# Fewer weight pieces split before the first batch of a cross-attention plus FFN kernel with staged high/low weights

A Trainium2 kernel in raw Bass, reviewed for correctness before it was run.

## The reference

~~~python
import numpy as np
import jax
import jax.numpy as jnp
def _softmax(x, axis=-1):
    return jax.nn.softmax(x, axis=axis)
def _gelu(x):
    return jax.nn.gelu(x, approximate=True)
def _silu(x):
    return jax.nn.silu(x)
def _sigmoid(x):
    return jax.nn.sigmoid(x)
def _layernorm(x, axis=-1, eps=1e-05):
    m = jnp.mean(x, axis=axis, keepdims=True)
    v = jnp.var(x, axis=axis, keepdims=True)
    return (x - m) / jnp.sqrt(v + eps)
def _scatter_add(tgt, idx, src, axis=0):
    return tgt.at[idx].add(src)
def _segment_sum(src, seg, n):
    return jax.ops.segment_sum(src, seg, n)
kernel_name = 'mk_xattn_ffn_d1_seqx_r4_acd5a2'
def setup_inputs(seed: int=0):
    np.random.seed(seed)
    _w = jnp.asarray
    def _rec_inputs():
        import jax
        import jax.numpy as jnp
        _rk = jax.random.key(seed)
        x = -0.0002928 + 1 * jax.random.normal(jax.random.fold_in(_rk, 1), (16, 256, 256), jnp.float32)
        _lenS = 256 - jax.random.randint(jax.random.fold_in(_rk, 7), (16,), 0, max(1, 256 // 4) + 1, jnp.int32)
        _lenS2 = 256 - jax.random.randint(jax.random.fold_in(_rk, 8), (16,), 0, max(1, 256 // 4) + 1, jnp.int32)
        _ctx_1024P = jax.random.normal(jax.random.fold_in(_rk, 11), (16, 16, 256), jnp.float32)
        _ctx_1024c = jax.random.dirichlet(jax.random.fold_in(_rk, 511), 0.3 * jnp.ones((16,), jnp.float32), (16, 256))
        _ctx_1024t = jnp.einsum('bsk,bkd->bsd', _ctx_1024c, _ctx_1024P)
        _ctx_1024t = _ctx_1024t * jax.lax.rsqrt(jnp.mean(jnp.square(_ctx_1024t)) + 1e-12) * 0.953939
        ctx_1024 = -1.39393e-06 + 0.999914 * (_ctx_1024t + 0.3 * jax.random.normal(jax.random.fold_in(_rk, 611), (16, 256, 256), jnp.float32))
        return (x, ctx_1024)
    x, ctx_1024 = _rec_inputs()
    def _L0_xattn_setup():
        import jax, jax.numpy as jnp
        import numpy as np
        import math
        EMBED_DIM = 256
        NUM_HEADS = 16
        HEAD_DIM = EMBED_DIM // NUM_HEADS
        BLOCK = 64
        SPARSITY = 0.05
        BATCH = 2
        SEQ = 512
        def _block_pattern(seq_len, block_size, sparsity_ratio, is_causal):
            nb = seq_len // block_size
            total = nb * nb
            keep = int(total * (1.0 - sparsity_ratio))
            idx = [(i, i) for i in range(nb)]
            band = max(1, int(math.sqrt(keep - nb) / 2))
            for i in range(nb):
                for o in range(1, band + 1):
                    if i + o < nb:
                        idx.append((i, i + o))
                        if not is_causal:
                            idx.append((i + o, i))
                    if not is_causal and i - o >= 0:
                        idx.append((i, i - o))
            for skip in (2, 4, 8, 16):
                if len(idx) >= keep:
                    break
                for i in range(0, nb - skip, skip):
                    if len(idx) < keep:
                        idx.append((i, i + skip))
                        if not is_causal and len(idx) < keep:
                            idx.append((i + skip, i))
            uniq = sorted(set(idx))
            if is_causal:
                uniq = [(r, c) for r, c in uniq if r >= c]
            uniq = uniq[:keep]
            rows = np.array([r for r, c in uniq], dtype=np.int32)
            cols = np.array([c for r, c in uniq], dtype=np.int32)
            return (rows, cols)
        ROWS, COLS = _block_pattern(SEQ, BLOCK, SPARSITY, is_causal=False)
        rng = jax.random.key(seed)
        ks = jax.random.split(rng, 7)
        wscale = EMBED_DIM ** (-0.5)
        return {'query': jax.random.normal(ks[0], (BATCH, SEQ, EMBED_DIM), jnp.float32), 'key': jax.random.normal(ks[1], (BATCH, SEQ, EMBED_DIM), jnp.float32), 'value': jax.random.normal(ks[2], (BATCH, SEQ, EMBED_DIM), jnp.float32), 'Wq': jax.random.normal(ks[3], (EMBED_DIM, EMBED_DIM), jnp.float32) * wscale, 'Wk': jax.random.normal(ks[4], (EMBED_DIM, EMBED_DIM), jnp.float32) * wscale, 'Wv': jax.random.normal(ks[5], (EMBED_DIM, EMBED_DIM), jnp.float32) * wscale, 'Wo': jax.random.normal(ks[6], (EMBED_DIM, EMBED_DIM), jnp.float32) * wscale}
    _L0_xattn_all = _L0_xattn_setup()
    _L0_xattn_in = {k: v for k, v in _L0_xattn_all.items() if k in ('Wq', 'Wk', 'Wv', 'Wo')}
    del _L0_xattn_all
    def _L0_ffn_setup():
        import jax, jax.numpy as jnp
        import numpy as np
        D_MODEL = 256
        HIDDEN = 1024
        N_ROUTING = 2
        key = jax.random.key(seed)
        ks = jax.random.split(key, 10)
        s = 0.02
        x = jax.random.normal(ks[0], (4, 1024, D_MODEL), dtype=jnp.float32)
        gate_w = jax.random.normal(ks[1], (N_ROUTING, D_MODEL), dtype=jnp.float32) * s
        w1 = jax.random.normal(ks[2], (N_ROUTING, D_MODEL, HIDDEN), dtype=jnp.float32) * s
        b1 = jax.random.normal(ks[3], (N_ROUTING, HIDDEN), dtype=jnp.float32) * s
        w2 = jax.random.normal(ks[4], (N_ROUTING, HIDDEN, D_MODEL), dtype=jnp.float32) * s
        b2 = jax.random.normal(ks[5], (N_ROUTING, D_MODEL), dtype=jnp.float32) * s
        sw1 = jax.random.normal(ks[6], (D_MODEL, HIDDEN), dtype=jnp.float32) * s
        sb1 = jax.random.normal(ks[7], (HIDDEN,), dtype=jnp.float32) * s
        sw2 = jax.random.normal(ks[8], (HIDDEN, D_MODEL), dtype=jnp.float32) * s
        sb2 = jax.random.normal(ks[9], (D_MODEL,), dtype=jnp.float32) * s
        return {'x': x, 'gate_w': gate_w, 'w1': w1, 'b1': b1, 'w2': w2, 'b2': b2, 'sw1': sw1, 'sb1': sb1, 'sw2': sw2, 'sb2': sb2}
    _L0_ffn_all = _L0_ffn_setup()
    _L0_ffn_in = {k: v for k, v in _L0_ffn_all.items() if k in ('gate_w', 'w1', 'b1', 'w2', 'b2', 'sw1', 'sb1', 'sw2', 'sb2')}
    del _L0_ffn_all
    return {'x': x, 'ctx_1024': ctx_1024, 'L0_xattn_Wq': _L0_xattn_in['Wq'], 'L0_xattn_Wk': _L0_xattn_in['Wk'], 'L0_xattn_Wv': _L0_xattn_in['Wv'], 'L0_xattn_Wo': _L0_xattn_in['Wo'], 'L0_ffn_gate_w': _L0_ffn_in['gate_w'], 'L0_ffn_w1': _L0_ffn_in['w1'], 'L0_ffn_b1': _L0_ffn_in['b1'], 'L0_ffn_w2': _L0_ffn_in['w2'], 'L0_ffn_b2': _L0_ffn_in['b2'], 'L0_ffn_sw1': _L0_ffn_in['sw1'], 'L0_ffn_sb1': _L0_ffn_in['sb1'], 'L0_ffn_sw2': _L0_ffn_in['sw2'], 'L0_ffn_sb2': _L0_ffn_in['sb2']}
def reference(x, ctx_1024, L0_xattn_Wq, L0_xattn_Wk, L0_xattn_Wv, L0_xattn_Wo, L0_ffn_gate_w, L0_ffn_w1, L0_ffn_b1, L0_ffn_w2, L0_ffn_b2, L0_ffn_sw1, L0_ffn_sb1, L0_ffn_sw2, L0_ffn_sb2):
    import jax
    import jax.numpy as jnp
    def _L0_xattn_ref(query, key, value, Wq, Wk, Wv, Wo):
        import jax, jax.numpy as jnp
        import numpy as np
        import math
        EMBED_DIM = 256
        NUM_HEADS = 16
        HEAD_DIM = EMBED_DIM // NUM_HEADS
        BLOCK = 64
        SPARSITY = 0.05
        BATCH = 2
        SEQ = 512
        def _block_pattern(seq_len, block_size, sparsity_ratio, is_causal):
            nb = seq_len // block_size
            total = nb * nb
            keep = int(total * (1.0 - sparsity_ratio))
            idx = [(i, i) for i in range(nb)]
            band = max(1, int(math.sqrt(keep - nb) / 2))
            for i in range(nb):
                for o in range(1, band + 1):
                    if i + o < nb:
                        idx.append((i, i + o))
                        if not is_causal:
                            idx.append((i + o, i))
                    if not is_causal and i - o >= 0:
                        idx.append((i, i - o))
            for skip in (2, 4, 8, 16):
                if len(idx) >= keep:
                    break
                for i in range(0, nb - skip, skip):
                    if len(idx) < keep:
                        idx.append((i, i + skip))
                        if not is_causal and len(idx) < keep:
                            idx.append((i + skip, i))
            uniq = sorted(set(idx))
            if is_causal:
                uniq = [(r, c) for r, c in uniq if r >= c]
            uniq = uniq[:keep]
            rows = np.array([r for r, c in uniq], dtype=np.int32)
            cols = np.array([c for r, c in uniq], dtype=np.int32)
            return (rows, cols)
        ROWS, COLS = _block_pattern(SEQ, BLOCK, SPARSITY, is_causal=False)
        B, S, E = query.shape
        nb = S // BLOCK
        scale = HEAD_DIM ** (-0.5)
        def proj_blocks(x, W):
            h = (x @ W.T).reshape(B, S, NUM_HEADS, HEAD_DIM).transpose(0, 2, 1, 3)
            return h.reshape(B, NUM_HEADS, nb, BLOCK, HEAD_DIM)
        qb = proj_blocks(query, Wq)
        kb = proj_blocks(key, Wk)
        vb = proj_blocks(value, Wv)
        rows = jnp.asarray(ROWS)
        cols = jnp.asarray(COLS)
        qg = qb[:, :, rows]
        kg = kb[:, :, cols]
        vg = vb[:, :, cols]
        scores = jnp.einsum('bhpqd,bhpkd->bhpqk', qg, kg) * scale
        attn = jax.nn.softmax(scores, axis=-1)
        ob = jnp.einsum('bhpqk,bhpkd->bhpqd', attn, vg)
        acc = jax.ops.segment_sum(ob.transpose(2, 0, 1, 3, 4), rows, num_segments=nb)
        out = acc.transpose(1, 2, 0, 3, 4).reshape(B, NUM_HEADS, S, HEAD_DIM)
        out = out.transpose(0, 2, 1, 3).reshape(B, S, E)
        return out @ Wo.T
    def _L0_ffn_ref(x, gate_w, w1, b1, w2, b2, sw1, sb1, sw2, sb2):
        import jax, jax.numpy as jnp
        import numpy as np
        D_MODEL = 256
        HIDDEN = 1024
        N_ROUTING = 2
        B, S, D = x.shape
        xf = x.reshape(-1, D)
        gate_scores = xf @ gate_w.T
        gate_probs = jax.nn.softmax(gate_scores, axis=-1)
        top1 = jnp.argmax(gate_probs, axis=-1)
        one_hot = jax.nn.one_hot(top1, N_ROUTING, dtype=xf.dtype)
        masked = xf[None, :, :] * one_hot.T[:, :, None]
        h = jax.nn.relu(jnp.einsum('end,edh->enh', masked, w1) + b1[:, None, :])
        expert_out = jnp.einsum('enh,ehd->end', h, w2) + b2[:, None, :]
        routing_output = expert_out.sum(axis=0)
        shared = jax.nn.relu(xf @ sw1 + sb1) @ sw2 + sb2
        return (routing_output + shared).reshape(B, S, D)
    x = x + _L0_xattn_ref(_layernorm(x, axis=-1), ctx_1024, ctx_1024, L0_xattn_Wq, L0_xattn_Wk, L0_xattn_Wv, L0_xattn_Wo)
    x = x + _L0_ffn_ref(_layernorm(x, axis=-1), L0_ffn_gate_w, L0_ffn_w1, L0_ffn_b1, L0_ffn_w2, L0_ffn_b2, L0_ffn_sw1, L0_ffn_sb1, L0_ffn_sw2, L0_ffn_sb2)
    return x
_drawn_inputs = setup_inputs
def setup_inputs(seed=0):
    import zlib
    import numpy as np
    out = dict(_drawn_inputs(seed))
    spreads = {}
    factors = {'L0_ffn_b1': 8.0, 'L0_ffn_b2': 6.892, 'L0_ffn_sb1': 23.105, 'L0_ffn_sb2': 8.0}
    for name, (base, spread) in spreads.items():
        noise = np.random.default_rng([zlib.crc32(name.encode()), seed]).standard_normal(out[name].shape)
        drawn = base * np.exp(spread * noise) if base else spread * noise
        out[name] = jnp.asarray(drawn.astype(out[name].dtype))
    for name, factor in factors.items():
        out[name] = (out[name] * factor).astype(out[name].dtype)
    return out
~~~

## The kernel before

This version passed the check below.

Parts that the change does not touch are left out, as marked.

~~~python
from contextlib import ExitStack
import concourse.bass as bass
from concourse import mybir
ALU = mybir.AluOpType
ACT = mybir.ActivationFunctionType
AX_X = mybir.AxisListType.X
F32 = mybir.dt.float32
F32R = mybir.dt.float32r
BF16 = mybir.dt.bfloat16
P = 128
BATCH, SEQ, D = 16, 256, 256
HEADS, HD = 16, 16
PAIRS = HEADS // 2
BLOCK = 64
NBLK = SEQ // BLOCK
HIDDEN = 1024
EXPERTS = 3
DC = D // P
TT = SEQ // P
HT = HIDDEN // P
UNITS = EXPERTS * HT // 2
PAIR_UP = {0: 6, 3: 7, 6: 8}
PAIR_DOWN = {1: 5, 4: 6, 7: 7}
SCORE_STEPS = ((0,), (1, 2, 3), (4, 5, 6), (7, 8), (9, 10, 11), (12, 13), (14, 15))
EARLY_PIECES = 4
EPS = 1e-5
QSCALE = HD ** -0.5
SHIFT_ROW = 96
SROWS = 16
S_JOBS = [("s", j) for j in range(PAIRS * TT)]
ST_JOBS = [("st", j) for j in range(HEADS)]
NEXT_JOBS = [("xT", 0), ("k", 0), ("q", 0), ("v", 0)]
CYCLE = (S_JOBS + [("mT", 0)] + NEXT_JOBS[:3] + ST_JOBS
         + [("at", 0), ("wo", 0), ("x2T", 0), NEXT_JOBS[3], ("mk", 0)])
WORK_BANKS = 3
PROJ_ORDER = (1, 0, 2, 3)
STAGES, LATE_STAGES = 7, 3
SLOTS = [n % STAGES for n in range(2 * STAGES)] + [n % LATE_STAGES for n in range(10)]
BANK = {job: n % WORK_BANKS for n, job in enumerate(CYCLE)}
BANK["mk", 0] = WORK_BANKS - 1
EVACUATED = {"s": ("max_done", PAIRS * TT), "st": ("exp_done", HEADS), "mT": ("m_lo", 1), "at": ("at_lo", 1),
             "wo": ("x1_done", 1), "xT": ("xT_lo", 1), "q": ("q_lo", 1), "k": ("k_lo", 1), "v": ("v_copied", 1),
             "x2T": ("x2_lo", 1), "mk": ("mask_copied", 1)}
SEMS = (
    "ident_loaded indicator_loaded consts_loaded proj_loaded0 proj_loaded1 proj_loaded2 proj_loaded3 "
    "stage_loaded0 stage_loaded1 stage_loaded2 stage_loaded3 stage_loaded4 stage_loaded5 stage_loaded6 x_loaded res_loaded ctx_loaded first_q_bounced first_k_bounced q_bounced k_bounced q_spread k_spread "
    "m_bounced shift_spread out_done "
    "xT_full q_full k_full v_full s_full mT_full st_full pv_done o_full at_full wo_full x2T_full mk_full "
    "hid_full w2_done "
    "proj_hi xT_hi q_hi k_hi c_hi v_copied mT_hi exp_done at_hi x2_hi mask_copied relu_done stage_hi "
    "bias_summed consts_made ln1_step ln2_step gate_step ln1_done xT_lo q_lo k_lo max_done m_lo inverted t_done at_lo x1_done ln2_done "
    "diag_done x2_lo y_done proj_lo stage_lo_dve "
    "zeroed stage_lo_pool x2_step x2_masked veps1_done veps2_done rstd1_done rstd2_done c_lo hl_done x1b_done"
).split()
def R(ap):
    return ap.bitcast(F32R)
def xattn_ffn(nc, x, ctxT, wT, w1, w2, b1, b2, gate_w, ident, indicator, blocksum, headsum, out):
    with ExitStack() as ctx:
        def sb(name, shape, dt=F32):
            return ctx.enter_context(nc.sbuf_tensor(name, shape, dt))
        def ps(name, shape):
            return ctx.enter_context(nc.psum_tensor(name, shape, F32))
        sem = {name: ctx.enter_context(nc.semaphore(name)) for name in SEMS}
        wp_hi, wp_lo = sb("wp_hi", [P, 4, DC, D]), sb("wp_lo", [P, 4, DC, D])
        w1_hi, w1_lo = sb("w1_hi", [P, EXPERTS, DC, HIDDEN]), sb("w1_lo", [P, EXPERTS, DC, HIDDEN])
        w2_hi, w2_lo = sb("w2_hi", [P, EXPERTS * HT, D]), sb("w2_lo", [P, EXPERTS * HT, D])
        id32, id16, ones16 = sb("id32", [P, P]), sb("id16", [P, P], BF16), sb("ones16", [P, P], BF16)
        bias1 = sb("bias1", [P, EXPERTS * HT])
        bias2 = sb("bias2", [P, D])
        gate = sb("gate", [P, 2, D])
        bsum, hsum = sb("bsum", [P, 32]), sb("hsum", [P, NBLK, 32])
        xin, x1, x1b = (sb(n, [P, TT, D]) for n in ("xin", "x1", "x1b"))
        xhat = sb("xhat", [P, TT, D])
        ctx_in = sb("ctx_in", [P, DC, SEQ])
        c_hi, c_lo = sb("c_hi_t", [P, DC, SEQ]), sb("c_lo_t", [P, DC, SEQ])
        a_hi, a_lo = sb("a_hi_t", [P, DC, SEQ]), sb("a_lo_t", [P, DC, SEQ])
        T = sb("T", [P, PAIRS, SEQ])
        qn = T[:, 0:4, :].rearrange("p (part c) t -> p part c t", part=2)
        kn = T[:, 4:8, :].rearrange("p (part c) t -> p part c t", part=2)
        QP, KP = sb("QP", [P, PAIRS, SEQ]), sb("KP", [P, PAIRS, 2, SEQ])
        V = sb("V", [P, TT, HEADS, 32])
        PT = sb("PT", [P, 4, TT, SEQ])
        nmax = sb("nmax", [P, TT, HEADS * NBLK])
        mT = sb("mT", [P, 2, P])
        X2 = sb("X2", [P, EXPERTS, 2, DC, SEQ])
        maskT = sb("maskT", [P, SEQ])
        diag = sb("diag", [P, TT, P], BF16)
        h32, hh, hl = (sb(n, [P, 2, 2, SEQ]) for n in ("h32", "hh", "hl"))
        stats, mv, rstd = sb("stats", [P, 2, TT, 6]), sb("mv", [P, 2, TT, 2]), sb("rstd", [P, 2, TT])
        veps, eps, power = sb("veps", [P, 2, TT]), sb("eps", [P, TT]), sb("power", [P, TT])
        pause = sb("pause", [1, 1])
        gsc, mask = sb("gsc", [P, 2, TT]), sb("mask", [P, TT])
        work = ps("work", [P, WORK_BANKS, 512])
        nd = ps("nd", [P, 2, 2, SEQ])
        hid, acc = ps("hid", [P, 2, 2, SEQ]), ps("acc", [P, TT, D])
        scratch_q = nc.dram_tensor("scratch_q", [2, D, SEQ], F32, kind="Internal").ap()
        scratch_k = nc.dram_tensor("scratch_k", [2, D, SEQ], F32, kind="Internal").ap()
        scratch_m = nc.dram_tensor("scratch_m", [2, HEADS * NBLK, SEQ], F32, kind="Internal").ap()
        def w1_piece(w, n):
            e, c, half = n // 4, n // 2 % 2, n % 2
            return w[:, e, c, 512 * half:512 * half + 512]
        def w2_piece(w, n):
            return w[:, 2 * n:2 * n + 2, :]
        pieces = [(w1_piece(w1, n), w1_piece(w1_hi, n), w1_piece(w1_lo, n)) for n in range(12)]
        pieces += [(w2_piece(w2, n), w2_piece(w2_hi, n), w2_piece(w2_lo, n)) for n in range(12)]
        def stage(n, like):
            s = (h32[:, 0], h32[:, 1], x1b[:, :, :], *(PT[:, k] for k in range(4)))[SLOTS[n]]
            s = s.rearrange("p a t -> p (a t)")
            return s.rearrange("p (a b) -> p a b", a=2) if len(like.shape) == 3 else s
        def loaded(n):
            return sem[f"stage_loaded{SLOTS[n]}"], 16 * SLOTS[:n + 1].count(SLOTS[n])
        def by_vector(n):
            return n % 2 == 1 and n < 2 * STAGES
        def low_done(n):
            return (sem["stage_lo_dve" if by_vector(n) else "stage_lo_pool"],
                    sum(by_vector(m) == by_vector(n) for m in range(n + 1)))
        def unit_pieces(u):
            n = EARLY_PIECES + 2 * (u - 1)
            return range(n, min(n + 2, len(pieces))) if u else ()
        block = ctx.enter_context(nc.Block())
        @block.sync
        def _(sp):
            def load_x(n, first=False):
                if not first:
                    sp.wait_ge(sem["ln1_done"], n)
                sp.dma_start(xin[:, :, :], x[n].rearrange("(t p) d -> p t d", p=P)).then_inc(sem["x_loaded"], 16)
            def load_residual(n, first=False):
                if not first:
                    sp.wait_ge(sem["x1b_done"], n)
                sp.dma_start(x1[:, :, :], x[n].rearrange("(t p) d -> p t d", p=P)).then_inc(sem["res_loaded"], 16)
            def load_ctx(n, first=False):
                if not first:
                    sp.wait_ge(sem["c_lo"], n)
                sp.dma_start(ctx_in[:, :, :], ctxT[n].rearrange("(c p) t -> p c t", p=P)) \
                    .then_inc(sem["ctx_loaded"], 16)
            def bounce(n, part_done, parts, scratch, done):
                sp.wait_ge(sem[part_done], n + 1)
                sp.dma_start(scratch.rearrange("h (c p) t -> p h c t", p=P), parts).then_inc(sem[done], 16)
            def spread(bounced, q_bounced, k_bounced):
                sp.wait_ge(sem[k_bounced], bounced)
                for slot, part in enumerate((0, 0, 1)):
                    src = scratch_k[part].rearrange("(p s d) t -> s d p t", s=2, d=HD)
                    for s in range(2):
                        r = 48 * s + 16 * slot
                        sp.dma_start(KP[r:r + HD, :, s, :], src[s]).then_inc(sem["k_spread"], 16)
                sp.wait_ge(sem[q_bounced], bounced)
                for slot, part in enumerate((0, 1, 0)):
                    src = scratch_q[part].rearrange("(p s d) t -> s d p t", s=2, d=HD)
                    for s in range(2):
                        r = 48 * s + 16 * slot
                        sp.dma_start(QP[r:r + HD, :, :], src[s]).then_inc(sem["q_spread"], 16)
            def bounces(n):
                bounce(n, "k_lo", kn, scratch_k, "k_bounced")
                bounce(n, "q_lo", qn, scratch_q, "q_bounced")
            def shift(n):
                sp.wait_ge(sem["m_lo"], n + 1)
                rows = HEADS * NBLK
                for t in range(TT):
                    sp.dma_start(scratch_m[:, :, P * t:P * t + P].rearrange("h r q -> r h q"),
                                 mT[rows * t:rows * t + rows, :, :]).then_inc(sem["m_bounced"], 16)
                sp.wait_ge(sem["m_bounced"], 32 * n + 32)
                for part in range(2):
                    r = SHIFT_ROW + 8 * part
                    sp.dma_start(QP[r:r + 8, :, :], scratch_m[part].rearrange("(p r) t -> r p t", r=8)) \
                        .then_inc(sem["shift_spread"], 16)
            def store(n):
                sp.wait_ge(sem["y_done"], n + 1)
                sp.dma_start(out[n].rearrange("(t p) d -> p t d", p=P), x1b[:, :, :]).then_inc(sem["out_done"], 16)
            def iteration(i, ffn, more, last_load=False):
                shift(i)
                if more:
                    bounces(i + 1)
                if ffn:
                    load_residual(i)
                if more:
                    assert HEADS == 16
                    sp.wait_ge(sem["st_full"], 16 * (i + 1))
                    spread(16 * (i + 1), "q_bounced", "k_bounced")
                if more and not last_load:
                    load_ctx(i + 2)
                    load_x(i + 2)
                if ffn:
                    store(i - 1)
            def load_projection(n):
                w = PROJ_ORDER[n]
                sp.dma_start(PT[:, w], wT[w]).then_inc(sem[f"proj_loaded{n}"], 16)
            load_x(0, first=True)
            load_projection(0)
            load_ctx(0, first=True)
            sp.dma_start(id32[:, :], ident).then_inc(sem["ident_loaded"], 16)
            load_projection(1)
            load_projection(2)
            load_projection(3)
            sp.dma_start(x1[SHIFT_ROW:SHIFT_ROW + SROWS, :, :], indicator).then_inc(sem["indicator_loaded"], 16)
            for dst, src in ((bias1[:, :], b1), (bsum[:, :], blocksum), (hsum[:, :, :], headsum),
                             (gate[:, :, :], bass.AP(tensor=gate_w.tensor, offset=0, ap=[[0, P], [D, 2], [1, D]])),
                             (maskT[:, :], bass.AP(tensor=b2.tensor, offset=0, ap=[[0, P], [1, D]])),
                             (mT[:, :, :].rearrange("p a b -> p (a b)"), bass.AP(tensor=b2.tensor, offset=D, ap=[[0, P], [1, D]])),
                             (bias2[:, :], bass.AP(tensor=b2.tensor, offset=2 * D, ap=[[0, P], [1, D]]))):
                sp.dma_start(dst, src).then_inc(sem["consts_loaded"], 16)
            bounce(0, "k_lo", kn, scratch_k, "first_k_bounced")
            bounce(0, "q_lo", qn, scratch_q, "first_q_bounced")
            sp.wait_ge(sem["zeroed"], 6)
            spread(16, "first_q_bounced", "first_k_bounced")
            sp.wait_ge(sem["consts_made"], 1)
            load_residual(0, first=True)
            load_ctx(1)
            load_x(1)
            iteration(0, False, True)
            with sp.Fori(1, BATCH - 2) as i:
                iteration(i, True, True)
            iteration(BATCH - 2, True, True, last_load=True)
            iteration(BATCH - 1, True, False)
            store(BATCH - 1)
            sp.wait_ge(sem["out_done"], 16 * BATCH)
        @block.tensor
        def _(pe):
            def claim(i, job, more=True):
                same = [j for j in CYCLE if BANK[j] == BANK[job] and (more or j not in NEXT_JOBS)]
                at = same.index(job)
                before, iteration = (same[at - 1], i) if at else (same[-1], i - 1)
                name, count = EVACUATED[before[0]]
                n = iteration + 1 if before in NEXT_JOBS else iteration
                value = n * count + before[1] + 1
                if type(value) is not int or value > 0:
# ... lines 226 to 427 left out
        def _(act):
# ... lines 429 to 525 left out
            front_v(0, acc[:, :, :])
            for n in range(EARLY_PIECES):
                split_high(n)
            iteration(0, False, True)
# ... lines 530 to 535 left out
        def _(dve):
# ... lines 537 to 683 left out
            nc.vector.tensor_tensor(bias2[:, :], bias2[:, :], mT[:, :, :].rearrange("p a b -> p (a b)"), ALU.add) \
                .then_inc(sem["consts_made"], 1)
            for n in range(EARLY_PIECES):
                if by_vector(n):
                    split_low(n)
# ... lines 689 to 694 left out
        def _(pool):
# ... lines 696 to 776 left out
            for n in range(LATE_STAGES, STAGES):
                load(n)
            for n in range(EARLY_PIECES):
                split_and_load(n)
            iteration(0, False, True)
# ... lines 782 to 787 left out
def kernel(**inputs):
# ... lines 789 to 830 left out
    args = [nc.dram_tensor(name, a.shape, F32, kind="ExternalInput").ap() for name, a in arrays.items()]
    out = nc.dram_tensor("out", (BATCH, SEQ, D), F32, kind="ExternalOutput").ap()
# ... lines 833 to 836 left out
~~~

## The change

The FFN weights arrive as 24 pieces through seven staging slots and are split into high and low parts by Scalar, Vector and GpSimd. Some pieces are split before the first batch and the rest in the unit slots of iteration 0, where no FFN runs yet. The change lowers the early count from four to two, so the first batch's attention starts sooner. Two more pieces move into the otherwise idle unit slots, and `unit_pieces` shifts the schedule by itself.

~~~diff
--- before.py
+++ after.py
@@ -21,9 +21,9 @@
 UNITS = EXPERTS * HT // 2
 PAIR_UP = {0: 6, 3: 7, 6: 8}
 PAIR_DOWN = {1: 5, 4: 6, 7: 7}
 SCORE_STEPS = ((0,), (1, 2, 3), (4, 5, 6), (7, 8), (9, 10, 11), (12, 13), (14, 15))
-EARLY_PIECES = 4
+EARLY_PIECES = 2
 EPS = 1e-5
 QSCALE = HD ** -0.5
 SHIFT_ROW = 96
 SROWS = 16
~~~

## The check

The check is the build for the chip, then a run in the instruction-level simulator with its race detector on. The run must end, and the outputs must be finite and agree with the reference within bounds. The ways it can end:

A. it passes
B. a data race: two accesses to the same memory (SBUF, PSUM or DRAM) that nothing orders, a PSUM bank conflict among them
C. a semaphore race: a wait that different increments can meet, or an increment or clear that is not ordered with a wait and can change what the wait sees
D. deadlock or hang: instructions wait on each other for ever, whether the build finds the cycle, the simulator stops, or the run times out
E. NaN or inf turns up in an output or on the way
F. wrong values: finite, but they differ from the reference by more than the check allows
G. a read of memory that was never written or still holds another tile's data, or an access out of bounds
H. the build refuses the kernel: no space, an operand or instruction that the hardware rules do not allow, or a check of the builder such as low-precision accumulation
I. the chip stops the program with an error

## The review, before the run

Much of the engine code is left out, so the review rests on the schedule that the visible lines fix.

**Coverage.** `UNITS` is 3·8/2 = 12, so units run 0 to 11. Before, unit u took pieces 4+2(u-1) and the next: unit 10 took 22 and 23, and unit 11 was empty. Now unit u takes 2u and 2u+1, and unit 11 takes 22 and 23. All 24 pieces are still split, provided every engine calls unit 11 in iteration 0. The clamp `min(n + 2, len(pieces))` was needed only if unit 11 was already being called.

**Semaphore totals.** `loaded(n)` and `low_done(n)` count by piece number and do not depend on `EARLY_PIECES`. The order of pieces on each engine is unchanged, so the totals agree. What moves is where the increments fall relative to other work.

**Slots.** `SLOTS` gives pieces 0–13 seven slots and pieces 14–23 slots 0–2. Slots 3–6 are `PT[:, 0..3]`, so pieces 10, 11, 12 and 13 are the last to sit in `PT`. The names and shapes indicate that `PT` also receives the exponentials of the pair phase, four heads in rotation.

**Least trusted place: pieces 12 and 13 against the first exponentials.** `PAIR_UP = {0: 6, 3: 7, 6: 8}` puts unit 6 in pair 0, so units 1–5 come before the pairs.
- Before, the pieces done by the end of unit 5 numbered 4 + 2·5 = 14 = `2 * STAGES`. Every `PT` slot was drained by the time the pairs began.
- Now the count is 2 + 2·5 = 12. Pieces 12 (`PT[:, 2]`) and 13 (`PT[:, 3]`) are split in unit 6, inside the phase that overwrites `PT`.

The engines meet only through semaphores, so the passing version needs something to hold Scalar's first write of `PT` until the low splits have read it. GpSimd does piece 12, the 7th `stage_lo_pool`. Vector does piece 13, the 7th `stage_lo_dve`.

The natural form is one wait on Scalar for the last `PT` pieces before the first exponential of iteration 0. A low split needs the high part, so it waits on `stage_hi`, which Scalar raises in `split_high`. If Scalar runs pair 0's exponentials before unit 6, it waits for `low_done(12)` while `split_high(12)` stands behind that wait in its own queue. GpSimd waits for Scalar, and nothing moves.

If the order for piece 13 came only through Vector's program order, the result is a race on `PT[:, 3]` instead. If the waits are per head, or unit 6 precedes the exponentials on Scalar, the version passes.

**x1b.** Piece 22 uses slot 2, which is `x1b`, and moves from unit 10 to unit 11. In FFN iterations unit 11 feeds `y_done`, which must precede the next `x1b`, so unit 11 should stand before that write in GpSimd's order. Likely safe.

**h32.** Piece 23 moves to unit 11 in `h32[:, 0]`. The first ReLU comes behind the up matmul and its weight waits. Likely safe.

**Weights used before being split.** Unit 0 needs pieces 0 and 2 (half 0 of both `c`), and piece 2 is no longer early. The unit slots of `iteration(0, False, True)` run no FFN, so this is likely harmless.

**Staging reloads.** Pieces 10–13 have no successor in their slots, so GpSimd owes no reload there. Pieces 14–16 still follow 7–9. Safe.

**Numerics, shapes, space.** Same operations, tiles and dtypes. No new failure, unless a hidden assertion ties `EARLY_PIECES` to `2 * STAGES`.

Chances: A 24%, B 13%, C 2%, D 50%, E 1%, F 4%, G 2%, H 4%, I 0%.

Forecast: D.

## The result

The version deadlocked.

~~~text
DeadlockException: Deadlock detected!
simulate(): machine quiescent with 12 timeline(s) still parked — deadlock:
  core 0 I-103: parked on SemWait { wait: SyncWait { sync_type: semaphore, id: 132, ant_name: Some("st_full"), wait_mode: sem_ge_imm, wait_value: Some(16), wait_reg: None }, receive_overhead_ns: 0 }
  core 0 I-2109: parked on SemWait { wait: SyncWait { sync_type: semaphore, id: 174, ant_name: Some("stage_lo_dve"), wait_mode: sem_ge_imm, wait_value: Some(7), wait_reg: None }, receive_overhead_ns: 4 }
  core 0 I-2723: parked on SemWait { wait: SyncWait { sync_type: semaphore, id: 153, ant_name: Some("stage_hi"), wait_mode: sem_ge_imm, wait_value: Some(14), wait_reg: None }, receive_overhead_ns: 7 }
  core 0 I-2726: parked on DeviceAcquire { device: Engine { engine: DVE, component: WAIT_STAGE }, role: OTHER, parts: DeviceParts { mask: 65535, mode: 0 } }
  core 0 I-3151: parked on SemWait { wait: SyncWait { sync_type: semaphore, id: 153, ant_name: Some("stage_hi"), wait_mode: sem_ge_imm, wait_value: Some(13), wait_reg: None }, receive_overhead_ns: 35 }
  core 0 I-3153: parked on DeviceAcquire { device: Engine { engine: Pool, component: WAIT_STAGE }, role: OTHER, parts: DeviceParts { mask: 65535, mode: 0 } }
  core 0 I-3155: parked on DeviceAcquire { device: Engine { engine: Pool, component: WAIT_STAGE }, role: OTHER, parts: DeviceParts { mask: 65535, mode: 0 } }
  core 0 I-361: parked on DeviceAcquire { device: Engine { engine: PE, component: WAIT_STAGE }, role: OTHER, parts: DeviceParts { mask: 65535, mode: 0 } }
  core 0 I-361: parked on SemWait { wait: SyncWait { sync_type: semaphore, id: 148, ant_name: Some("exp_done"), wait_mode: sem_ge_imm, wait_value: Some(1), wait_reg: None }, receive_overhead_ns: 29 }
  core 0 I-362: parked on DeviceAcquire { device: Engine { engine: PE, component: WAIT_STAGE }, role: OTHER, parts: DeviceParts { mask: 65535, mode: 0 } }
  core 0 I-364: parked on DeviceAcquire { device: Engine { engine: PE, component: WAIT_STAGE }, role: OTHER, parts: DeviceParts { mask: 65535, mode: 0 } }
  Core 0: ACT waits for DVE, DVE waits for ACT.
  The program has branches, so an instruction said to be still to come may never run.
  Core 0: ACT is stuck at I-2109 (EventSemaphore, just before kernel.py:461): stage_lo_dve (Sem174) is 6 and must be >= 7. DVE I-2723 (TensorTensor, kernel.py:621) would add 1, but DVE is stuck at it.
[cut]
~~~

## The repair

A later version passed the same check. Against the failing version:

~~~diff
--- before.py
+++ after.py
@@ -15,20 +15,20 @@
 NBLK = SEQ // BLOCK
 HIDDEN = 1024
 EXPERTS = 3
 DC = D // P
 TT = SEQ // P
 HT = HIDDEN // P
 UNITS = EXPERTS * HT // 2
 PAIR_UP = {0: 6, 3: 7, 6: 8}
 PAIR_DOWN = {1: 5, 4: 6, 7: 7}
-SCORE_STEPS = ((0,), (1, 2, 3), (4, 5, 6), (7, 8), (9, 10, 11), (12, 13), (14, 15))
-EARLY_PIECES = 2
+SCORE_STEPS = ((0,), (1, 2, 3), (4, 5, 6), (7, 8), (9, 10), (11, 12, 13), (14, 15))
+EARLY_PIECES = 4
 EPS = 1e-5
 QSCALE = HD ** -0.5
 SHIFT_ROW = 96
 SROWS = 16
 S_JOBS = [("s", j) for j in range(PAIRS * TT)]
 ST_JOBS = [("st", j) for j in range(HEADS)]
 NEXT_JOBS = [("xT", 0), ("k", 0), ("q", 0), ("v", 0)]
 CYCLE = (S_JOBS + [("mT", 0)] + NEXT_JOBS[:3] + ST_JOBS
          + [("at", 0), ("wo", 0), ("x2T", 0), NEXT_JOBS[3], ("mk", 0)])
~~~

## Why

**The fault.** `EARLY_PIECES = 2` feeds `n = EARLY_PIECES + 2 * (u - 1)` in `unit_pieces` and so delays the whole split schedule by two pieces.

With four early pieces, units 1 to 5 bring the count to 4 + 2·5 = 14, which is pieces 0 to 13. With two, the count is 2 + 2·5 = 12, and pieces 12 and 13 fall to unit 6. `PAIR_UP` starts with `{0: 6, ...}`, which by its name places unit 6 in pair 0, after the score steps.

Pieces 12 and 13 sit in `PT[:, 2]` and `PT[:, 3]`, because `SLOTS` is `n % STAGES` for the first 14 pieces. Scalar has a wait that protects this staging memory, and that wait did not move with the schedule.

**The message, in code order.**
- On Scalar the waiter comes first: I-2109 needs `stage_lo_dve` at 7 and finds 6. `by_vector` picks the odd pieces below 14, which are 1, 3, 5, 7, 9, 11 and 13. The seventh increment is therefore piece 13's low split.
- Still ahead on Scalar stand the high splits of pieces 12 and 13, which would raise `stage_hi` to 13 and 14.
- Vector is stuck at I-2723, the instruction that would add the seventh increment. It needs `stage_hi` at 14.

Scalar waits for Vector's low split of piece 13. Vector waits for Scalar's high split of piece 13, which Scalar cannot reach.

GpSimd shows the same arithmetic: I-3151 needs `stage_hi` at 13, which fits piece 12. Since 13 is not met, `stage_hi` is at most 12, the count worked out above for the end of unit 5.

**Downstream waiters.** Tensor waits at I-361 for `exp_done` at 1, so no head's exponentials had been signalled. SP waits at I-103 for `st_full` at 16. With i = 0 that is `sp.wait_ge(sem["st_full"], 16 * (i + 1))`, the one before `spread` in the first iteration. The `DeviceAcquire` lines name the wait stages of Vector, GpSimd and Tensor. Apart from I-361, which is listed under both kinds of wait, they fit instructions queued behind the stuck ones.

**The repair.** `EARLY_PIECES = 4` removes the fault. It brings the count to 14 by the end of unit 5, so the high splits of pieces 12 and 13 stand before Scalar's wait. The low splits can then finish, and the seventh increment of `stage_lo_dve` arrives. This cures the cycle: the protecting wait stays and becomes satisfiable.

The `SCORE_STEPS` edit moves score job 11 from one step to the next and is not needed to remove the deadlock. The version before the change had the old `SCORE_STEPS` with `EARLY_PIECES = 4` and passed. The tuple has seven steps in both forms.

By the same formula `EARLY_PIECES = 3` gives 13 by the end of unit 5 and leaves piece 13 for unit 6. The cycle through Vector should remain (not run).

**Not settled.** Scalar's code is left out, so the text of the wait before line 461 and its exact place relative to unit 6 are inferred from the stuck values. Scalar cannot have passed a wait for the seventh `stage_lo_pool`, since the low split of piece 12 needs its high split first; whether Scalar would still meet such a wait is not shown. `EARLY_PIECES = 2` with the new `SCORE_STEPS` was not run.

## On a chip

The chip would hang too: these are plain semaphore waits between engine queues, and neither engine can reach the increment that the other needs. The Trainium skill's page "Debugging Trainium Hangs" lists an unsatisfiable set of semaphore waits as a cause of kernel-level hangs; how such a hang would be reported for this kernel was not run.

## The review in hindsight

The forecast was right. The deciding step was the count "Now the count is 2 + 2·5 = 12", set against `SLOTS` and `PAIR_UP`. It put pieces 12 and 13 in `PT` past the end of the score steps, and the run agrees: the open waits on `stage_hi` are for 13 and 14, and `exp_done` is still below 1.

The next step was also right: a wait on Scalar for the low splits, with the high splits behind it in Scalar's own queue.

One leg was named differently from the tool. The review closed the loop through piece 12, with "GpSimd waits for Scalar". For piece 13 it offered a race if "the order for piece 13 came only through Vector's program order". The loop the tool names runs through Vector and piece 13, on an explicit wait for `stage_lo_dve`. GpSimd is parked on the same shortage. The visible `low_done` already gives a semaphore and a count for either engine's pieces, which made a wait on each the likelier form. The 13% for a race reflected Scalar code that was left out.

## What to carry to other kernels

When a constant shifts a work schedule, recompute for each fixed wait how many items are done by the time that wait is reached, not only whether all items are still covered. A wait that protects borrowed staging memory becomes a deadlock if a producer step for the awaited item now stands behind it on the same engine. Semaphore totals can stay correct while the position of the increments in each queue makes a wait unsatisfiable.
